# CIN tower kernel: part of the product tiles moved from VectorE to GpSimd, with the multiplicand held in PSUM and the semaphore scheme rebuilt

A Trainium2 kernel in raw Bass, reviewed for correctness before it was run.

## The reference

~~~python
import numpy as np
import jax
import jax.numpy as jnp
def _softmax(x, axis=-1):
    return jax.nn.softmax(x, axis=axis)
def _gelu(x):
    return jax.nn.gelu(x, approximate=True)
def _silu(x):
    return jax.nn.silu(x)
def _sigmoid(x):
    return jax.nn.sigmoid(x)
def _layernorm(x, axis=-1, eps=1e-05):
    m = jnp.mean(x, axis=axis, keepdims=True)
    v = jnp.var(x, axis=axis, keepdims=True)
    return (x - m) / jnp.sqrt(v + eps)
def _scatter_add(tgt, idx, src, axis=0):
    return tgt.at[idx].add(src)
def _segment_sum(src, seg, n):
    return jax.ops.segment_sum(src, seg, n)
kernel_name = 'mk_dlrm_tower_d1_rec_r8_dcca1a'
def setup_inputs(seed: int=0):
    np.random.seed(seed)
    _w = jnp.asarray
    def _rec_inputs():
        import jax
        import jax.numpy as jnp
        _tk = jax.random.key(seed)
        dense_ctx = jax.random.normal(jax.random.fold_in(_tk, 190), (1024, 16), jnp.float32)
        ids = jnp.stack([jax.random.randint(jax.random.fold_in(_tk, 200 + f), (1024,), 0, v, jnp.int32) for f, v in enumerate([12500, 1250, 12500, 125000, 12500, 1250, 1250, 1000, 1000, 1250, 12500, 12500, 125000, 125000, 1250, 12500, 12500, 125000, 1250, 1000, 1000, 125000, 125000, 125000, 125000, 1000, 12500, 125000, 12500, 1250, 125000, 1000])], axis=1)
        tbl_0 = 0.05 * jax.random.normal(jax.random.fold_in(_tk, 500 + 0), (12500, 16), jnp.float32)
        tbl_1 = 0.05 * jax.random.normal(jax.random.fold_in(_tk, 500 + 1), (1250, 16), jnp.float32)
        tbl_2 = 0.05 * jax.random.normal(jax.random.fold_in(_tk, 500 + 2), (12500, 16), jnp.float32)
        tbl_3 = 0.05 * jax.random.normal(jax.random.fold_in(_tk, 500 + 3), (125000, 16), jnp.float32)
        tbl_4 = 0.05 * jax.random.normal(jax.random.fold_in(_tk, 500 + 4), (12500, 16), jnp.float32)
        tbl_5 = 0.05 * jax.random.normal(jax.random.fold_in(_tk, 500 + 5), (1250, 16), jnp.float32)
        tbl_6 = 0.05 * jax.random.normal(jax.random.fold_in(_tk, 500 + 6), (1250, 16), jnp.float32)
        tbl_7 = 0.05 * jax.random.normal(jax.random.fold_in(_tk, 500 + 7), (1000, 16), jnp.float32)
        tbl_8 = 0.05 * jax.random.normal(jax.random.fold_in(_tk, 500 + 8), (1000, 16), jnp.float32)
        tbl_9 = 0.05 * jax.random.normal(jax.random.fold_in(_tk, 500 + 9), (1250, 16), jnp.float32)
        tbl_10 = 0.05 * jax.random.normal(jax.random.fold_in(_tk, 500 + 10), (12500, 16), jnp.float32)
        tbl_11 = 0.05 * jax.random.normal(jax.random.fold_in(_tk, 500 + 11), (12500, 16), jnp.float32)
        tbl_12 = 0.05 * jax.random.normal(jax.random.fold_in(_tk, 500 + 12), (125000, 16), jnp.float32)
        tbl_13 = 0.05 * jax.random.normal(jax.random.fold_in(_tk, 500 + 13), (125000, 16), jnp.float32)
        tbl_14 = 0.05 * jax.random.normal(jax.random.fold_in(_tk, 500 + 14), (1250, 16), jnp.float32)
        tbl_15 = 0.05 * jax.random.normal(jax.random.fold_in(_tk, 500 + 15), (12500, 16), jnp.float32)
        tbl_16 = 0.05 * jax.random.normal(jax.random.fold_in(_tk, 500 + 16), (12500, 16), jnp.float32)
        tbl_17 = 0.05 * jax.random.normal(jax.random.fold_in(_tk, 500 + 17), (125000, 16), jnp.float32)
        tbl_18 = 0.05 * jax.random.normal(jax.random.fold_in(_tk, 500 + 18), (1250, 16), jnp.float32)
        tbl_19 = 0.05 * jax.random.normal(jax.random.fold_in(_tk, 500 + 19), (1000, 16), jnp.float32)
        tbl_20 = 0.05 * jax.random.normal(jax.random.fold_in(_tk, 500 + 20), (1000, 16), jnp.float32)
        tbl_21 = 0.05 * jax.random.normal(jax.random.fold_in(_tk, 500 + 21), (125000, 16), jnp.float32)
        tbl_22 = 0.05 * jax.random.normal(jax.random.fold_in(_tk, 500 + 22), (125000, 16), jnp.float32)
        tbl_23 = 0.05 * jax.random.normal(jax.random.fold_in(_tk, 500 + 23), (125000, 16), jnp.float32)
        tbl_24 = 0.05 * jax.random.normal(jax.random.fold_in(_tk, 500 + 24), (125000, 16), jnp.float32)
        tbl_25 = 0.05 * jax.random.normal(jax.random.fold_in(_tk, 500 + 25), (1000, 16), jnp.float32)
        tbl_26 = 0.05 * jax.random.normal(jax.random.fold_in(_tk, 500 + 26), (12500, 16), jnp.float32)
        tbl_27 = 0.05 * jax.random.normal(jax.random.fold_in(_tk, 500 + 27), (125000, 16), jnp.float32)
        tbl_28 = 0.05 * jax.random.normal(jax.random.fold_in(_tk, 500 + 28), (12500, 16), jnp.float32)
        tbl_29 = 0.05 * jax.random.normal(jax.random.fold_in(_tk, 500 + 29), (1250, 16), jnp.float32)
        tbl_30 = 0.05 * jax.random.normal(jax.random.fold_in(_tk, 500 + 30), (125000, 16), jnp.float32)
        tbl_31 = 0.05 * jax.random.normal(jax.random.fold_in(_tk, 500 + 31), (1000, 16), jnp.float32)
        _rk = jax.random.fold_in(_tk, 7)
        W_top1 = 0.0693375 * jax.random.normal(jax.random.fold_in(_tk, 801), (208, 512), jnp.float32)
        W_top2 = 0.0441942 * jax.random.normal(jax.random.fold_in(_tk, 802), (512, 256), jnp.float32)
        W_top3 = 0.0625 * jax.random.normal(jax.random.fold_in(_tk, 803), (256, 1), jnp.float32)
        b_top1 = jnp.zeros((512,), jnp.float32)
        b_top2 = jnp.zeros((256,), jnp.float32)
        return (dense_ctx, ids, tbl_0, tbl_1, tbl_2, tbl_3, tbl_4, tbl_5, tbl_6, tbl_7, tbl_8, tbl_9, tbl_10, tbl_11, tbl_12, tbl_13, tbl_14, tbl_15, tbl_16, tbl_17, tbl_18, tbl_19, tbl_20, tbl_21, tbl_22, tbl_23, tbl_24, tbl_25, tbl_26, tbl_27, tbl_28, tbl_29, tbl_30, tbl_31, W_top1, b_top1, W_top2, b_top2, W_top3)
    dense_ctx, ids, tbl_0, tbl_1, tbl_2, tbl_3, tbl_4, tbl_5, tbl_6, tbl_7, tbl_8, tbl_9, tbl_10, tbl_11, tbl_12, tbl_13, tbl_14, tbl_15, tbl_16, tbl_17, tbl_18, tbl_19, tbl_20, tbl_21, tbl_22, tbl_23, tbl_24, tbl_25, tbl_26, tbl_27, tbl_28, tbl_29, tbl_30, tbl_31, W_top1, b_top1, W_top2, b_top2, W_top3 = _rec_inputs()
    def _L0_rec_setup():
        import jax, jax.numpy as jnp
        import numpy as np
        B, M, D = (2048, 32, 16)
        LAYERS = [64, 64, 64]
        key = jax.random.key(seed)
        ks = jax.random.split(key, 4)
        inp = {'embeddings': jax.random.normal(ks[0], (B, M, D), dtype=jnp.float32)}
        hk_1 = M
        for i, hk in enumerate(LAYERS):
            scale = (2.0 / (M * hk_1 + hk)) ** 0.5
            inp[f'W{i}'] = jax.random.normal(ks[i + 1], (M, hk_1, hk), dtype=jnp.float32) * scale
            hk_1 = hk
        return inp
    _L0_rec_all = _L0_rec_setup()
    _L0_rec_in = {k: v for k, v in _L0_rec_all.items() if k in ('W0', 'W1', 'W2')}
    del _L0_rec_all
    return {'dense_ctx': dense_ctx, 'ids': ids, 'tbl_0': tbl_0, 'tbl_1': tbl_1, 'tbl_2': tbl_2, 'tbl_3': tbl_3, 'tbl_4': tbl_4, 'tbl_5': tbl_5, 'tbl_6': tbl_6, 'tbl_7': tbl_7, 'tbl_8': tbl_8, 'tbl_9': tbl_9, 'tbl_10': tbl_10, 'tbl_11': tbl_11, 'tbl_12': tbl_12, 'tbl_13': tbl_13, 'tbl_14': tbl_14, 'tbl_15': tbl_15, 'tbl_16': tbl_16, 'tbl_17': tbl_17, 'tbl_18': tbl_18, 'tbl_19': tbl_19, 'tbl_20': tbl_20, 'tbl_21': tbl_21, 'tbl_22': tbl_22, 'tbl_23': tbl_23, 'tbl_24': tbl_24, 'tbl_25': tbl_25, 'tbl_26': tbl_26, 'tbl_27': tbl_27, 'tbl_28': tbl_28, 'tbl_29': tbl_29, 'tbl_30': tbl_30, 'tbl_31': tbl_31, 'W_top1': W_top1, 'b_top1': b_top1, 'W_top2': W_top2, 'b_top2': b_top2, 'W_top3': W_top3, 'L0_rec_W0': _L0_rec_in['W0'], 'L0_rec_W1': _L0_rec_in['W1'], 'L0_rec_W2': _L0_rec_in['W2']}
def reference(dense_ctx, ids, tbl_0, tbl_1, tbl_2, tbl_3, tbl_4, tbl_5, tbl_6, tbl_7, tbl_8, tbl_9, tbl_10, tbl_11, tbl_12, tbl_13, tbl_14, tbl_15, tbl_16, tbl_17, tbl_18, tbl_19, tbl_20, tbl_21, tbl_22, tbl_23, tbl_24, tbl_25, tbl_26, tbl_27, tbl_28, tbl_29, tbl_30, tbl_31, W_top1, b_top1, W_top2, b_top2, W_top3, L0_rec_W0, L0_rec_W1, L0_rec_W2):
    import jax
    import jax.numpy as jnp
    def _L0_rec_ref(embeddings, W0, W1, W2):
        import jax, jax.numpy as jnp
        import numpy as np
        B, M, D = (2048, 32, 16)
        LAYERS = [64, 64, 64]
        x0 = embeddings
        xk = x0
        outs = []
        for W in (W0, W1, W2):
            xk = jax.nn.relu(jnp.einsum('bmd,bhd,mhk->bkd', x0, xk, W))
            outs.append(jnp.sum(xk, axis=2))
        return jnp.concatenate(outs, axis=1)
    e = jnp.stack([tbl_0[ids[:, 0]], tbl_1[ids[:, 1]], tbl_2[ids[:, 2]], tbl_3[ids[:, 3]], tbl_4[ids[:, 4]], tbl_5[ids[:, 5]], tbl_6[ids[:, 6]], tbl_7[ids[:, 7]], tbl_8[ids[:, 8]], tbl_9[ids[:, 9]], tbl_10[ids[:, 10]], tbl_11[ids[:, 11]], tbl_12[ids[:, 12]], tbl_13[ids[:, 13]], tbl_14[ids[:, 14]], tbl_15[ids[:, 15]], tbl_16[ids[:, 16]], tbl_17[ids[:, 17]], tbl_18[ids[:, 18]], tbl_19[ids[:, 19]], tbl_20[ids[:, 20]], tbl_21[ids[:, 21]], tbl_22[ids[:, 22]], tbl_23[ids[:, 23]], tbl_24[ids[:, 24]], tbl_25[ids[:, 25]], tbl_26[ids[:, 26]], tbl_27[ids[:, 27]], tbl_28[ids[:, 28]], tbl_29[ids[:, 29]], tbl_30[ids[:, 30]], tbl_31[ids[:, 31]]], axis=1)
    z = _L0_rec_ref(e, L0_rec_W0, L0_rec_W1, L0_rec_W2)
    z = z.reshape(z.shape[0], -1)
    h = jnp.concatenate([z, dense_ctx], axis=1)
    h = jnp.maximum(h @ W_top1 + b_top1, 0.0)
    h = jnp.maximum(h @ W_top2 + b_top2, 0.0)
    y = h @ W_top3
    return y
_drawn_inputs = setup_inputs
def setup_inputs(seed=0):
    import zlib
    import numpy as np
    out = dict(_drawn_inputs(seed))
    spreads = {'b_top1': (0.0, 2.0), 'b_top2': (0.0, 0.8)}
    factors = {'tbl_0': 8.0,
     'tbl_1': 8.0,
     'tbl_2': 8.0,
     'tbl_3': 8.0,
     'tbl_4': 8.0,
     'tbl_5': 8.0,
     'tbl_6': 8.0,
     'tbl_7': 8.0,
     'tbl_8': 8.0,
     'tbl_9': 8.0,
     'tbl_10': 8.0,
     'tbl_11': 8.0,
     'tbl_12': 8.0,
     'tbl_13': 8.0,
     'tbl_14': 8.0,
     'tbl_15': 8.0,
     'tbl_16': 8.0,
     'tbl_17': 8.0,
     'tbl_18': 8.0,
     'tbl_19': 8.0,
     'tbl_20': 8.0,
     'tbl_21': 8.0,
     'tbl_22': 8.0,
     'tbl_23': 8.0,
     'tbl_24': 8.0,
     'tbl_25': 8.0,
     'tbl_26': 8.0,
     'tbl_27': 8.0,
     'tbl_28': 8.0,
     'tbl_29': 8.0,
     'tbl_30': 8.0,
     'tbl_31': 8.0,
     'L0_rec_W0': 3.626,
     'L0_rec_W1': 8.0,
     'L0_rec_W2': 8.0,
     'dense_ctx': 7.609}
    for name, (base, spread) in spreads.items():
        noise = np.random.default_rng([zlib.crc32(name.encode()), seed]).standard_normal(out[name].shape)
        drawn = base * np.exp(spread * noise) if base else spread * noise
        out[name] = jnp.asarray(drawn.astype(out[name].dtype))
    for name, factor in factors.items():
        out[name] = (out[name] * factor).astype(out[name].dtype)
    return out
~~~

## The kernel before

This version passed the check below.

~~~python
from contextlib import ExitStack
import concourse.bass as bass
from concourse import mybir
F32 = mybir.dt.float32
I32 = mybir.dt.int32
ALU = mybir.AluOpType
ACT = mybir.ActivationFunctionType
AX_X = mybir.AxisListType.X
P = 128
BATCH = 1024
FIELDS = 32
DIM = 16
MAPS = 64
DENSE = 16
HID1, HID2 = 512, 256
ROWS = [12500, 1250, 12500, 125000, 12500, 1250, 1250, 1000, 1000, 1250, 12500, 12500, 125000, 125000, 1250,
        12500, 12500, 125000, 1250, 1000, 1000, 125000, 125000, 125000, 125000, 1000, 12500, 125000, 12500,
        1250, 125000, 1000]
COLS = BATCH * DIM
HALF = 512
PAIR = 2 * HALF
STEPS = COLS // PAIR
STEP_B = BATCH // STEPS
HALF_B = STEP_B // 2
QUART = P // FIELDS
GATHERS = STEP_B // QUART
GROUP = 2
TILES = FIELDS * MAPS // P
GROUPS = TILES // GROUP
SHIFT_TILES = 4
SHIFT_GROUPS = SHIFT_TILES // GROUP
SCRATCH_ROWS = FIELDS + FIELDS // 2
RING = 3
PER_STEP = 2 * GROUPS + SHIFT_GROUPS
X0_LOADS = 16 * QUART * (1 + SHIFT_TILES)
def first(s):
    return isinstance(s, int) and s == 0
def cin_tower_kernel(nc, table, ids, id_offset, dense_t, w0_a, w0_b, w0_sq, w1, w2,
                     wt1_a, wt1_b, bt1, wt2, bt2, wt3, x0_rows, out):
    with ExitStack() as ctx:
        def sb(name, shape, dt=F32):
            return ctx.enter_context(nc.sbuf_tensor(name, shape, dt))
        def bank(name):
            return ctx.enter_context(nc.psum_tensor(name, [P, HALF], F32))
        def sem(name):
            return ctx.enter_context(nc.semaphore(name))
        ids_sb = sb("ids_sb", [P, BATCH // QUART], I32)
        off_sb = sb("off_sb", [P, GATHERS], I32)
        row_sb = sb("row_sb", [P, 2, GATHERS], I32)
        emb = sb("emb", [P, 2, GATHERS * DIM])
        w0a_sb = sb("w0a_sb", [P, SHIFT_TILES, MAPS])
        w0b_sb = sb("w0b_sb", [P, SHIFT_TILES, MAPS])
        w0s_sb = sb("w0s_sb", [P, SHIFT_TILES, MAPS])
        wsq_in = sb("wsq_in", [P, MAPS])
        wsq_sb = sb("wsq_sb", [P, MAPS])
        w1_sb = sb("w1_sb", [P, TILES, MAPS])
        w2_sb = sb("w2_sb", [P, TILES, MAPS])
        x0x4 = sb("x0x4", [P, PAIR])
        x0sh = sb("x0sh", [P, SHIFT_TILES, PAIR])
        x0bc = sb("x0bc", [P, TILES, PAIR])
        prod = sb("prod", [P, RING, GROUP, PAIR])
        squares = sb("squares", [P, PAIR])
        x1 = sb("x1", [P, PAIR])
        x2 = sb("x2", [P, PAIR])
        relu = sb("relu", [P, 3, HALF])
        z = sb("z", [P, 3, STEPS * HALF_B])
        zt_a = sb("zt_a", [P, BATCH])
        zt_b = sb("zt_b", [MAPS + DENSE, BATCH])
        wt1a_sb = sb("wt1a_sb", [P, HID1])
        wt1b_sb = sb("wt1b_sb", [MAPS + DENSE, HID1])
        wt2_sb = sb("wt2_sb", [P, HID1 // P, HID2])
        wt3_sb = sb("wt3_sb", [P, HID2 // P])
        bt1_sb = sb("bt1_sb", [P, HID1 // P])
        bt2_sb = sb("bt2_sb", [P, HID2 // P])
        h1 = x0bc[:, 0:2, :].rearrange("p a (b n) -> p (a b) n", b=2)
        h2 = x0bc[:, 2:3, :].rearrange("p a (b n) -> p (a b) n", b=2)
        y_sb = sb("y_sb", [1, BATCH])
        y0_ps, y1_ps, y2_ps = bank("y0_ps"), bank("y1_ps"), bank("y2_ps")
        mlp_ps = [bank(f"mlp_ps{i}") for i in range(4)]
        ids_in = sem("ids_in")
        weights_in = sem("weights_in")
        mlp_in = sem("mlp_in")
        gathered = [sem(f"gathered{i}") for i in range(2)]
        scratch_out = [sem(f"scratch_out{i}") for i in range(2)]
        x0_in = sem("x0_in")
        bc_in = [sem(f"bc_in{g}") for g in range(GROUPS)]
        w0_ready = sem("w0_ready")
        products = sem("products")
        products_used = sem("products_used")
        squared = sem("squared")
        squares_used = sem("squares_used")
        relu_done = [sem(f"relu{l}_done") for l in range(3)]
        spread_done = [sem(f"spread{l}_done") for l in range(2)]
        summed = [sem(f"summed{l}") for l in range(3)]
        zt_ready = sem("zt_ready")
        mlp_mm = sem("mlp_mm")
        mlp_act = sem("mlp_act")
        stored = sem("stored")
        def layer0_end(s):
            return SHIFT_GROUPS if first(s) else s * PER_STEP - (GROUPS - SHIFT_GROUPS)
        def layer1_end(s):
            return PER_STEP * s + SHIFT_GROUPS + GROUPS
        def layer2_end(s, last=False):
            return PER_STEP * s + SHIFT_GROUPS + PER_STEP - (SHIFT_GROUPS if last else 0)
        assert PER_STEP % RING == 0
        def slot0(s):
            return 0 if first(s) else (SHIFT_GROUPS + GROUPS) % RING
        SLOT1 = SHIFT_GROUPS % RING
        def slot2(last=False):
            return (SHIFT_GROUPS + GROUPS + (0 if last else SHIFT_GROUPS)) % RING
        block = ctx.enter_context(nc.Block())
        def cols(s):
            return bass.ds(s * PAIR, PAIR)
        @block.sync
        def _(sp):
            sp.dma_start(ids_sb[:], ids).then_inc(ids_in, 16)
            sp.dma_start(off_sb[:], id_offset).then_inc(ids_in, 16)
            for dst, src in ((w0a_sb, w0_a), (w0b_sb, w0_b), (wsq_in, w0_sq), (w1_sb, w1), (w2_sb, w2)):
                sp.dma_start(dst[:], src).then_inc(weights_in, 16)
            for dst, src in ((wt1a_sb[:], wt1_a), (wt1b_sb[:], wt1_b), (wt2_sb[:], wt2), (wt3_sb[:], wt3),
                             (bt1_sb[:], bt1), (bt2_sb[:], bt2), (zt_b[MAPS:, :], dense_t)):
                sp.dma_start(dst, src).then_inc(mlp_in, 16)
            def store_scratch(s, turn, n):
                sp.wait_ge(gathered[turn], n * 16 * GATHERS)
                sp.dma_start(x0_rows[0:FIELDS, cols(s)].rearrange("f (q c) -> f q c", q=QUART),
                             emb[:, turn, :]).then_inc(scratch_out[turn], 16)
                sp.dma_start(x0_rows[FIELDS:SCRATCH_ROWS, cols(s)].rearrange("f (q c) -> f q c", q=QUART),
                             emb[0:QUART * (SCRATCH_ROWS - FIELDS), turn, :]).then_inc(scratch_out[turn], 16)
            def load_x0(s):
                for g in range(QUART):
                    part = slice(FIELDS * g, FIELDS * (g + 1))
                    sp.dma_start(x0x4[part, :], x0_rows[0:FIELDS, cols(s)]).then_inc(x0_in, 16)
                    for t in range(SHIFT_TILES):
                        shift = QUART * t + g + 1
                        sp.dma_start(x0sh[part, t, :],
                                     x0_rows[shift:shift + FIELDS, cols(s)]).then_inc(x0_in, 16)
            def load_broadcast(s, g):
                view = x0_rows[0:FIELDS, cols(s)].rearrange("(g t h) c -> g h t c", t=GROUP, h=2)
                for h in range(2):
                    sp.dma_start(x0bc[MAPS * h:MAPS * (h + 1), GROUP * g:GROUP * (g + 1), :],
                                 view[g, h].unsqueeze(0).to_broadcast([MAPS, GROUP, PAIR])).then_inc(bc_in[g], 16)
            def step(s, turn, n):
                sp.wait_ge(scratch_out[turn], n * 32)
                sp.wait_ge(products_used, layer0_end(s))
                load_x0(s + 1)
                for g in range(GROUPS):
                    sp.wait_ge(products, layer2_end(s) - GROUPS + g + 1)
                    load_broadcast(s + 1, g)
            store_scratch(0, 0, 1)
            sp.wait_ge(scratch_out[0], 32)
            load_x0(0)
            for g in range(GROUPS):
                load_broadcast(0, g)
            store_scratch(1, 1, 1)
            store_scratch(2, 0, 2)
            step(0, 1, 1)
            with sp.Fori(0, (STEPS - 4) // 2) as i:
                store_scratch(i * 2 + 3, 1, i + 2)
                step(i * 2 + 1, 0, i + 2)
                store_scratch(i * 2 + 4, 0, i + 3)
                step(i * 2 + 2, 1, i + 2)
            store_scratch(STEPS - 1, 1, STEPS // 2)
            step(STEPS - 3, 0, STEPS // 2)
            step(STEPS - 2, 1, STEPS // 2)
            sp.wait_ge(mlp_act, 2 * (HID1 // P + HID2 // P + 1))
            sp.dma_start(out.rearrange("b o -> o b"), y_sb[:]).then_inc(stored, 16)
            sp.wait_ge(stored, 16)
        @block.gpsimd
        def _(pool):
            pool.wait_ge(ids_in, 32)
            def gather(s, turn, n, reuse=True):
                if reuse:
                    pool.wait_ge(scratch_out[turn], n * 32)
                pool.tensor_tensor(row_sb[:, turn, :], ids_sb[:, bass.ds(s * GATHERS, GATHERS)], off_sb[:],
                                   ALU.add)
                pool.drain()
                for n in range(GATHERS):
                    pool.indirect_dma_start(emb[:, turn, DIM * n:DIM * (n + 1)], None, table,
                                            bass.IndirectOffsetOnAxis(row_sb[:, turn, n:n + 1], 0)
                                            ).then_inc(gathered[turn], 16)
            def square(s):
                pool.wait_ge(x0_in, X0_LOADS * (s + 1))
                if not first(s):
                    pool.wait_ge(squares_used, s)
                pool.tensor_tensor(squares[:], x0x4[:], x0x4[:], ALU.mult).then_inc(squared, 1)
            gather(0, 0, 0, reuse=False)
            gather(1, 1, 0, reuse=False)
            square(0)
            gather(2, 0, 1)
            square(1)
            gather(3, 1, 1)
            with pool.Fori(1, STEPS // 2 - 1) as i:
                square(i * 2)
                gather(i * 2 + 2, 0, i + 1)
                square(i * 2 + 1)
                gather(i * 2 + 3, 1, i + 1)
            square(STEPS - 2)
            square(STEPS - 1)
        @block.vector
        def _(dve):
            dve.wait_ge(weights_in, 16 * 5)
            dve.tensor_tensor(w0s_sb[:], w0a_sb[:], w0b_sb[:], ALU.add).then_inc(w0_ready, 1)
            dve.tensor_scalar(wsq_sb[:], wsq_in[:], 1.0 / QUART, None, ALU.mult).then_inc(w0_ready, 1)
            dve.wait_ge(w0_ready, 1)
            own = slice(P - FIELDS, P)
            dve.tensor_copy(w0s_sb[own, SHIFT_TILES - 1, :], w0a_sb[own, SHIFT_TILES - 1, :]).then_inc(w0_ready, 1)
            def product(end, slot, left, right, fresh=False):
                if not fresh:
                    dve.wait_ge(products_used, end - RING)
                dve.tensor_tensor(prod[:, slot, :, :], left,
                                  right.unsqueeze(1).to_broadcast([P, GROUP, PAIR]), ALU.mult).then_inc(products, 1)
            def layer0(s):
                dve.wait_ge(x0_in, X0_LOADS * (s + 1))
                for g in range(SHIFT_GROUPS):
                    end = layer0_end(s) - SHIFT_GROUPS + g + 1
                    product(end, (slot0(s) + g) % RING, x0sh[:, GROUP * g:GROUP * (g + 1), :], x0x4[:], first(s))
            def layer(s, l, x, slot, end):
                dve.wait_ge(spread_done[l - 1], 4 * (s + 1))
                for g in range(GROUPS):
                    if l == 1:
                        dve.wait_ge(bc_in[g], 32 * (s + 1))
                    product(end - GROUPS + g + 1, (slot + g) % RING, x0bc[:, GROUP * g:GROUP * (g + 1), :], x[:],
                            first(s) and l == 1 and SHIFT_GROUPS + g < RING)
            def sums(s, l):
                dve.wait_ge(relu_done[l], s + 1)
                dve.tensor_reduce(z[:, l, bass.ds(s * HALF_B, HALF_B)],
                                  relu[:, l, :].rearrange("p (b d) -> p b d", d=DIM), AX_X,
                                  ALU.add).then_inc(summed[l], 1)
            def step(s, last=False):
                layer(s, 1, x1, SLOT1, layer1_end(s))
                sums(s, 0)
                if not first(s):
                    sums(s - 1, 2)
                if not last:
                    layer0(s + 1)
                layer(s, 2, x2, slot2(last), layer2_end(s, last))
                sums(s, 1)
            layer0(0)
            step(0)
            with dve.Fori(1, STEPS - 1) as s:
                step(s)
            step(STEPS - 1, last=True)
            sums(STEPS - 1, 2)
            for l in range(3):
                dve.wait_ge(summed[l], STEPS)
            for l, dst in enumerate((zt_a[0:MAPS, :], zt_a[MAPS:P, :], zt_b[0:MAPS, :])):
                halves = dst.rearrange("p (s h b) -> p s h b", h=2, b=HALF_B)
                for h in range(2):
                    dve.tensor_copy(halves[:, :, h, :],
                                    z[MAPS * h:MAPS * (h + 1), l, :].rearrange("p (s b) -> p s b", b=HALF_B)
                                    ).then_inc(zt_ready, 1)
        @block.scalar
        def _(act):
            def finish(s, l, ps, x=None, x_read=None):
                if x is not None:
                    if x_read is not None:
                        act.wait_ge(products, x_read)
                    for h in range(2):
                        for copy in range(2):
                            act.activation(x[MAPS * copy:MAPS * (copy + 1), HALF * h:HALF * (h + 1)],
                                           ps[MAPS * h:MAPS * (h + 1), :], ACT.Relu).then_inc(spread_done[l], 1)
                if not first(s):
                    act.wait_ge(summed[l], s)
                act.activation(relu[:, l, :], ps[:], ACT.Relu).then_inc(relu_done[l], 1)
            def step(s, last=False):
                act.wait_ge(products_used, layer1_end(s))
                finish(s, 1, y1_ps, x2, None if first(s) else layer2_end(s - 1))
                if not last:
                    act.wait_ge(products_used, layer0_end(s + 1))
                    finish(s + 1, 0, y0_ps, x1, layer1_end(s))
                act.wait_ge(products_used, layer2_end(s, last))
                finish(s, 2, y2_ps)
            act.wait_ge(products_used, layer0_end(0))
            finish(0, 0, y0_ps, x1)
            step(0)
            with act.Fori(1, STEPS - 1) as s:
                step(s)
            step(STEPS - 1, last=True)
            act.wait_ge(mlp_in, 16 * 7)
            n = 0
            for c in range(2):
                for j in range(HID1 // P):
                    n += 1
                    act.wait_ge(mlp_mm, n)
                    act.activation(h1[:, j, :], mlp_ps[(n - 1) % 4][:], ACT.Relu,
                                   bias=bt1_sb[:, j:j + 1]).then_inc(mlp_act, 1)
                for j in range(HID2 // P):
                    n += 1
                    act.wait_ge(mlp_mm, n)
                    act.activation(h2[:, j, :], mlp_ps[(n - 1) % 4][:], ACT.Relu,
                                   bias=bt2_sb[:, j:j + 1]).then_inc(mlp_act, 1)
                n += 1
                act.wait_ge(mlp_mm, n)
                act.activation(y_sb[:, HALF * c:HALF * (c + 1)], mlp_ps[(n - 1) % 4][0:1, :],
                               ACT.Copy).then_inc(mlp_act, 1)
        @block.tensor
        def _(pe):
            def contract(ps, w, moving, first, final):
                for h in range(2):
                    last = pe.matmul(ps[MAPS * h:MAPS * (h + 1), :], w, moving[:, HALF * h:HALF * (h + 1)],
                                     start=first, stop=final)
                return last
            def groups(end, slot, count, ps, w, start):
                for g in range(count):
                    pe.wait_ge(products, end - count + g + 1)
                    for t in range(GROUP):
                        last = contract(ps, w[:, GROUP * g + t, :], prod[:, (slot + g) % RING, t, :],
                                        start and g == 0 and t == 0, g == count - 1 and t == GROUP - 1)
                    last.then_inc(products_used, 1)
            def layer0(s):
                if not first(s):
                    pe.wait_ge(spread_done[0], 4 * s)
                    pe.wait_ge(relu_done[0], s)
                pe.wait_ge(squared, s + 1)
                contract(y0_ps, wsq_sb[:], squares[:], True, False).then_inc(squares_used, 1)
                groups(layer0_end(s), slot0(s), SHIFT_GROUPS, y0_ps, w0s_sb, False)
            def layer(s, l, ps, w, slot, end):
                if not first(s):
                    if l == 1:
                        pe.wait_ge(spread_done[1], 4 * s)
                    pe.wait_ge(relu_done[l], s)
                groups(end, slot, GROUPS, ps, w, True)
            def step(s, last=False):
                layer(s, 1, y1_ps, w1_sb, SLOT1, layer1_end(s))
                if not last:
                    layer0(s + 1)
                layer(s, 2, y2_ps, w2_sb, slot2(last), layer2_end(s, last))
            pe.wait_ge(w0_ready, 3)
            pe.wait_ge(weights_in, 16 * 5)
            layer0(0)
            step(0)
            with pe.Fori(1, STEPS - 1) as s:
                step(s)
            step(STEPS - 1, last=True)
            pe.wait_ge(zt_ready, 6)
            pe.wait_ge(mlp_in, 16 * 7)
            n = 0
            def target():
                if n >= 4:
                    pe.wait_ge(mlp_act, n - 3)
                return mlp_ps[n % 4]
            for c in range(2):
                b = slice(HALF * c, HALF * (c + 1))
                for j in range(HID1 // P):
                    ps = target()
                    out_f = slice(P * j, P * (j + 1))
                    pe.matmul(ps[:], wt1a_sb[:, out_f], zt_a[:, b], start=True, stop=False)
                    pe.matmul(ps[:], wt1b_sb[:, out_f], zt_b[:, b], start=False, stop=True).then_inc(mlp_mm, 1)
                    n += 1
                for j in range(HID2 // P):
                    ps = target()
                    pe.wait_ge(mlp_act, n - j)
                    for k in range(HID1 // P):
                        last = pe.matmul(ps[:], wt2_sb[:, k, P * j:P * (j + 1)], h1[:, k, :], start=k == 0,
                                         stop=k == HID1 // P - 1)
                    last.then_inc(mlp_mm, 1)
                    n += 1
                ps = target()
                pe.wait_ge(mlp_act, n)
                for k in range(HID2 // P):
                    last = pe.matmul(ps[0:1, :], wt3_sb[:, k:k + 1], h2[:, k, :], start=k == 0,
                                     stop=k == HID2 // P - 1)
                last.then_inc(mlp_mm, 1)
                n += 1
def kernel(**inputs):
    import numpy as np
    import concourse.bacc as bacc
    from concourse.bass_utils import run_bass_kernel_spmd
    get = {k: np.asarray(v) for k, v in inputs.items()}
    w0 = get["L0_rec_W0"]
    m = np.arange(FIELDS)
    shift = QUART * np.arange(SHIFT_TILES)[None, None, :] + np.arange(QUART)[:, None, None] + 1
    other = (m[None, :, None] + shift) % FIELDS
    own = np.broadcast_to(m[None, :, None], other.shape)
    offsets = np.concatenate([[0], np.cumsum(ROWS)[:-1]]).astype(np.int32)
    def rows_of(w):
        return w.reshape(TILES, P, MAPS).transpose(1, 0, 2)
    arrays = {
        "table": np.concatenate([get[f"tbl_{f}"] for f in range(FIELDS)], axis=0),
        "ids": get["ids"].T.reshape(FIELDS, STEPS, QUART, GATHERS).transpose(0, 2, 1, 3).reshape(P, -1),
        "id_offset": np.repeat(offsets, QUART)[:, None].repeat(GATHERS, axis=1),
        "dense_t": get["dense_ctx"].T,
        "w0_a": w0[own, other].reshape(P, SHIFT_TILES, MAPS),
        "w0_b": w0[other, own].reshape(P, SHIFT_TILES, MAPS),
        "w0_sq": np.tile(w0[m, m], (QUART, 1)),
        "w1": rows_of(get["L0_rec_W1"]),
        "w2": rows_of(get["L0_rec_W2"]),
        "wt1_a": get["W_top1"][0:P],
        "wt1_b": get["W_top1"][P:],
        "bt1": get["b_top1"].reshape(HID1 // P, P).T,
        "wt2": get["W_top2"].reshape(HID1 // P, P, HID2).transpose(1, 0, 2),
        "bt2": get["b_top2"].reshape(HID2 // P, P).T,
        "wt3": get["W_top3"].reshape(HID2 // P, P).T,
    }
    arrays = {k: np.ascontiguousarray(a) for k, a in arrays.items()}
    nc = bacc.Bacc("TRN2", target_bir_lowering=False, num_devices=1)
    args = [nc.dram_tensor(k, a.shape, mybir.dt.from_np(a.dtype), kind="ExternalInput").ap()
            for k, a in arrays.items()]
    x0_rows = nc.dram_tensor("x0_rows", [SCRATCH_ROWS, COLS], F32, kind="Internal").ap()
    out = nc.dram_tensor("out", [BATCH, 1], F32, kind="ExternalOutput").ap()
    cin_tower_kernel(nc, *args, x0_rows, out)
    r = run_bass_kernel_spmd(nc, [arrays], core_ids=[0])
    return r.results[0]["out"]
~~~

## The change

The change divides the outer-product work of CIN layers 1 and 2: VectorE keeps 13 of the 16 tiles and GpSimd multiplies the last three into `pool_prod`. VectorE's multiplicand moves to PSUM (`x1_ps`, `x2_ps`), so each VectorE product has one SBUF input and stays off the read port it shares with GpSimd. ScalarE copies the multiplicand back to SBUF (`x1_sb`, `x2_sb`) for GpSimd, and places x0 in `x1_ps` for layer 0. The gathers are split around the GpSimd products, the ring grows to four slots, and the MLP reuses the new PSUM banks.

~~~diff
--- before.py
+++ after.py
@@ -25,13 +25,17 @@
 QUART = P // FIELDS
 GATHERS = STEP_B // QUART
 GROUP = 2
 TILES = FIELDS * MAPS // P
-GROUPS = TILES // GROUP
+POOL_TILES = 3
+GROUPS = -(-(TILES - POOL_TILES) // GROUP)
+GROUP_TILES = [range(GROUP * g, min(GROUP * (g + 1), TILES - POOL_TILES)) for g in range(GROUPS)]
+POOL_RANGE = range(TILES - POOL_TILES, TILES)
 SHIFT_TILES = 4
 SHIFT_GROUPS = SHIFT_TILES // GROUP
+SHIFT_RANGES = [range(GROUP * g, GROUP * (g + 1)) for g in range(SHIFT_GROUPS)]
 SCRATCH_ROWS = FIELDS + FIELDS // 2
-RING = 3
+RING = 4
 PER_STEP = 2 * GROUPS + SHIFT_GROUPS
 X0_LOADS = 16 * QUART * (1 + SHIFT_TILES)
 def first(s):
     return isinstance(s, int) and s == 0
@@ -59,10 +63,11 @@
         x0sh = sb("x0sh", [P, SHIFT_TILES, PAIR])
         x0bc = sb("x0bc", [P, TILES, PAIR])
         prod = sb("prod", [P, RING, GROUP, PAIR])
         squares = sb("squares", [P, PAIR])
-        x1 = sb("x1", [P, PAIR])
-        x2 = sb("x2", [P, PAIR])
+        pool_prod = sb("pool_prod", [P, POOL_TILES, PAIR])
+        x1_sb = sb("x1_sb", [P, PAIR])
+        x2_sb = sb("x2_sb", [P, PAIR])
         relu = sb("relu", [P, 3, HALF])
         z = sb("z", [P, 3, STEPS * HALF_B])
         zt_a = sb("zt_a", [P, BATCH])
         zt_b = sb("zt_b", [MAPS + DENSE, BATCH])
@@ -75,23 +80,30 @@
         h1 = x0bc[:, 0:2, :].rearrange("p a (b n) -> p (a b) n", b=2)
         h2 = x0bc[:, 2:3, :].rearrange("p a (b n) -> p (a b) n", b=2)
         y_sb = sb("y_sb", [1, BATCH])
         y0_ps, y1_ps, y2_ps = bank("y0_ps"), bank("y1_ps"), bank("y2_ps")
-        mlp_ps = [bank(f"mlp_ps{i}") for i in range(4)]
+        x1_ps = ctx.enter_context(nc.psum_tensor("x1_ps", [P, 2, HALF], F32))
+        x2_ps = ctx.enter_context(nc.psum_tensor("x2_ps", [P, 2, HALF], F32))
+        mlp_ps = [x1_ps[:, 0, :], x1_ps[:, 1, :], x2_ps[:, 0, :], x2_ps[:, 1, :]]
         ids_in = sem("ids_in")
         weights_in = sem("weights_in")
         mlp_in = sem("mlp_in")
         gathered = [sem(f"gathered{i}") for i in range(2)]
         scratch_out = [sem(f"scratch_out{i}") for i in range(2)]
         x0_in = sem("x0_in")
         bc_in = [sem(f"bc_in{g}") for g in range(GROUPS)]
+        bc_pool_in = sem("bc_pool_in")
         w0_ready = sem("w0_ready")
         products = sem("products")
         products_used = sem("products_used")
+        pool_products = sem("pool_products")
+        pool_products_used = sem("pool_products_used")
+        x0_placed = sem("x0_placed")
         squared = sem("squared")
         squares_used = sem("squares_used")
         relu_done = [sem(f"relu{l}_done") for l in range(3)]
         spread_done = [sem(f"spread{l}_done") for l in range(2)]
+        copied = [sem(f"copied{l}") for l in range(2)]
         summed = [sem(f"summed{l}") for l in range(3)]
         zt_ready = sem("zt_ready")
         mlp_mm = sem("mlp_mm")
         mlp_act = sem("mlp_act")
@@ -133,25 +145,31 @@
                     for t in range(SHIFT_TILES):
                         shift = QUART * t + g + 1
                         sp.dma_start(x0sh[part, t, :],
                                      x0_rows[shift:shift + FIELDS, cols(s)]).then_inc(x0_in, 16)
-            def load_broadcast(s, g):
-                view = x0_rows[0:FIELDS, cols(s)].rearrange("(g t h) c -> g h t c", t=GROUP, h=2)
+            def load_broadcast(s, tiles, arrived):
+                view = x0_rows[0:FIELDS, cols(s)].rearrange("(t h) c -> h t c", h=2)
+                a, b = tiles[0], tiles[-1] + 1
                 for h in range(2):
-                    sp.dma_start(x0bc[MAPS * h:MAPS * (h + 1), GROUP * g:GROUP * (g + 1), :],
-                                 view[g, h].unsqueeze(0).to_broadcast([MAPS, GROUP, PAIR])).then_inc(bc_in[g], 16)
+                    sp.dma_start(x0bc[MAPS * h:MAPS * (h + 1), a:b, :],
+                                 view[h, a:b].unsqueeze(0).to_broadcast([MAPS, b - a, PAIR])).then_inc(arrived, 16)
             def step(s, turn, n):
                 sp.wait_ge(scratch_out[turn], n * 32)
                 sp.wait_ge(products_used, layer0_end(s))
                 load_x0(s + 1)
                 for g in range(GROUPS):
                     sp.wait_ge(products, layer2_end(s) - GROUPS + g + 1)
-                    load_broadcast(s + 1, g)
+                    load_broadcast(s + 1, GROUP_TILES[g], bc_in[g])
+                    if g == GROUPS // 2:
+                        sp.wait_ge(pool_products, s * 2 + 2)
+                        load_broadcast(s + 1, POOL_RANGE, bc_pool_in)
             store_scratch(0, 0, 1)
             sp.wait_ge(scratch_out[0], 32)
             load_x0(0)
             for g in range(GROUPS):
-                load_broadcast(0, g)
+                load_broadcast(0, GROUP_TILES[g], bc_in[g])
+                if g == 1:
+                    load_broadcast(0, POOL_RANGE, bc_pool_in)
             store_scratch(1, 1, 1)
             store_scratch(2, 0, 2)
             step(0, 1, 1)
             with sp.Fori(0, (STEPS - 4) // 2) as i:
@@ -167,74 +185,94 @@
             sp.wait_ge(stored, 16)
         @block.gpsimd
         def _(pool):
             pool.wait_ge(ids_in, 32)
-            def gather(s, turn, n, reuse=True):
+            def rows(s, turn, n, reuse=True):
                 if reuse:
                     pool.wait_ge(scratch_out[turn], n * 32)
-                pool.tensor_tensor(row_sb[:, turn, :], ids_sb[:, bass.ds(s * GATHERS, GATHERS)], off_sb[:],
-                                   ALU.add)
+                pool.tensor_tensor(row_sb[:, turn, :], ids_sb[:, bass.ds(s * GATHERS, GATHERS)], off_sb[:], ALU.add)
                 pool.drain()
-                for n in range(GATHERS):
+            def gather(turn, part):
+                for n in range(GATHERS)[part]:
                     pool.indirect_dma_start(emb[:, turn, DIM * n:DIM * (n + 1)], None, table,
                                             bass.IndirectOffsetOnAxis(row_sb[:, turn, n:n + 1], 0)
                                             ).then_inc(gathered[turn], 16)
             def square(s):
                 pool.wait_ge(x0_in, X0_LOADS * (s + 1))
                 if not first(s):
                     pool.wait_ge(squares_used, s)
                 pool.tensor_tensor(squares[:], x0x4[:], x0x4[:], ALU.mult).then_inc(squared, 1)
-            gather(0, 0, 0, reuse=False)
-            gather(1, 1, 0, reuse=False)
+            def layer(s, l, x):
+                pool.wait_ge(copied[l - 1], s + 1)
+                if l == 1:
+                    pool.wait_ge(bc_pool_in, 32 * (s + 1))
+                if not (first(s) and l == 1):
+                    pool.wait_ge(pool_products_used, s * 2 + l - 1)
+                pool.tensor_tensor(pool_prod[:], x0bc[:, POOL_RANGE[0]:, :],
+                                   x[:].unsqueeze(1).to_broadcast([P, POOL_TILES, PAIR]),
+                                   ALU.mult).then_inc(pool_products, 1)
+            def step(s, turn=None, n=None):
+                layer(s, 1, x1_sb)
+                if not (isinstance(s, int) and s == STEPS - 1):
+                    square(s + 1)
+                if turn is not None:
+                    rows(s + 3, turn, n)
+                    gather(turn, slice(0, GATHERS // 2))
+                layer(s, 2, x2_sb)
+                if turn is not None:
+                    gather(turn, slice(GATHERS // 2, GATHERS))
+            rows(0, 0, 0, reuse=False)
+            gather(0, slice(None))
+            rows(1, 1, 0, reuse=False)
+            gather(1, slice(None))
             square(0)
-            gather(2, 0, 1)
-            square(1)
-            gather(3, 1, 1)
-            with pool.Fori(1, STEPS // 2 - 1) as i:
-                square(i * 2)
-                gather(i * 2 + 2, 0, i + 1)
-                square(i * 2 + 1)
-                gather(i * 2 + 3, 1, i + 1)
-            square(STEPS - 2)
-            square(STEPS - 1)
+            rows(2, 0, 1)
+            gather(0, slice(None))
+            step(0, 1, 1)
+            with pool.Fori(0, (STEPS - 4) // 2) as i:
+                step(i * 2 + 1, 0, i + 2)
+                step(i * 2 + 2, 1, i + 2)
+            for s in range(STEPS - 3, STEPS):
+                step(s)
         @block.vector
         def _(dve):
             dve.wait_ge(weights_in, 16 * 5)
             dve.tensor_tensor(w0s_sb[:], w0a_sb[:], w0b_sb[:], ALU.add).then_inc(w0_ready, 1)
             dve.tensor_scalar(wsq_sb[:], wsq_in[:], 1.0 / QUART, None, ALU.mult).then_inc(w0_ready, 1)
             dve.wait_ge(w0_ready, 1)
             own = slice(P - FIELDS, P)
             dve.tensor_copy(w0s_sb[own, SHIFT_TILES - 1, :], w0a_sb[own, SHIFT_TILES - 1, :]).then_inc(w0_ready, 1)
-            def product(end, slot, left, right, fresh=False):
+            def product(end, slot, tiles, left, right, fresh=False):
                 if not fresh:
                     dve.wait_ge(products_used, end - RING)
-                dve.tensor_tensor(prod[:, slot, :, :], left,
-                                  right.unsqueeze(1).to_broadcast([P, GROUP, PAIR]), ALU.mult).then_inc(products, 1)
+                right = right[:].rearrange("p h c -> p (h c)").unsqueeze(1).to_broadcast([P, len(tiles), PAIR])
+                dve.tensor_tensor(prod[:, slot, 0:len(tiles), :], left[:, tiles[0]:tiles[-1] + 1, :], right,
+                                  ALU.mult).then_inc(products, 1)
             def layer0(s):
-                dve.wait_ge(x0_in, X0_LOADS * (s + 1))
+                dve.wait_ge(x0_placed, s + 1)
                 for g in range(SHIFT_GROUPS):
                     end = layer0_end(s) - SHIFT_GROUPS + g + 1
-                    product(end, (slot0(s) + g) % RING, x0sh[:, GROUP * g:GROUP * (g + 1), :], x0x4[:], first(s))
+                    product(end, (slot0(s) + g) % RING, range(GROUP * g, GROUP * (g + 1)), x0sh, x1_ps, first(s))
             def layer(s, l, x, slot, end):
                 dve.wait_ge(spread_done[l - 1], 4 * (s + 1))
                 for g in range(GROUPS):
                     if l == 1:
                         dve.wait_ge(bc_in[g], 32 * (s + 1))
-                    product(end - GROUPS + g + 1, (slot + g) % RING, x0bc[:, GROUP * g:GROUP * (g + 1), :], x[:],
+                    product(end - GROUPS + g + 1, (slot + g) % RING, GROUP_TILES[g], x0bc, x,
                             first(s) and l == 1 and SHIFT_GROUPS + g < RING)
             def sums(s, l):
                 dve.wait_ge(relu_done[l], s + 1)
                 dve.tensor_reduce(z[:, l, bass.ds(s * HALF_B, HALF_B)],
                                   relu[:, l, :].rearrange("p (b d) -> p b d", d=DIM), AX_X,
                                   ALU.add).then_inc(summed[l], 1)
             def step(s, last=False):
-                layer(s, 1, x1, SLOT1, layer1_end(s))
+                layer(s, 1, x1_ps, SLOT1, layer1_end(s))
                 sums(s, 0)
                 if not first(s):
                     sums(s - 1, 2)
                 if not last:
                     layer0(s + 1)
-                layer(s, 2, x2, slot2(last), layer2_end(s, last))
+                layer(s, 2, x2_ps, slot2(last), layer2_end(s, last))
                 sums(s, 1)
             layer0(0)
             step(0)
             with dve.Fori(1, STEPS - 1) as s:
@@ -250,29 +288,39 @@
                                     z[MAPS * h:MAPS * (h + 1), l, :].rearrange("p (s b) -> p s b", b=HALF_B)
                                     ).then_inc(zt_ready, 1)
         @block.scalar
         def _(act):
-            def finish(s, l, ps, x=None, x_read=None):
+            def place_x0(s):
+                act.wait_ge(x0_in, X0_LOADS * (s + 1))
+                if not first(s):
+                    act.wait_ge(products, layer1_end(s - 1))
+                act.activation(x1_ps[:].rearrange("p h c -> p (h c)"), x0x4[:], ACT.Copy).then_inc(x0_placed, 1)
+            def finish(s, l, ps, x=None, x_sb=None):
                 if x is not None:
-                    if x_read is not None:
-                        act.wait_ge(products, x_read)
                     for h in range(2):
                         for copy in range(2):
-                            act.activation(x[MAPS * copy:MAPS * (copy + 1), HALF * h:HALF * (h + 1)],
+                            act.activation(x[MAPS * copy:MAPS * (copy + 1), h, :],
                                            ps[MAPS * h:MAPS * (h + 1), :], ACT.Relu).then_inc(spread_done[l], 1)
+                    act.wait_ge(spread_done[l], 4 * (s + 1))
+                    act.activation(x_sb[:], x[:].rearrange("p h c -> p (h c)"), ACT.Copy).then_inc(copied[l], 1)
                 if not first(s):
                     act.wait_ge(summed[l], s)
                 act.activation(relu[:, l, :], ps[:], ACT.Relu).then_inc(relu_done[l], 1)
             def step(s, last=False):
+                if not last:
+                    place_x0(s + 1)
                 act.wait_ge(products_used, layer1_end(s))
-                finish(s, 1, y1_ps, x2, None if first(s) else layer2_end(s - 1))
+                act.wait_ge(pool_products_used, s * 2 + 1)
+                finish(s, 1, y1_ps, x2_ps, x2_sb)
                 if not last:
                     act.wait_ge(products_used, layer0_end(s + 1))
-                    finish(s + 1, 0, y0_ps, x1, layer1_end(s))
+                    finish(s + 1, 0, y0_ps, x1_ps, x1_sb)
                 act.wait_ge(products_used, layer2_end(s, last))
+                act.wait_ge(pool_products_used, s * 2 + 2)
                 finish(s, 2, y2_ps)
+            place_x0(0)
             act.wait_ge(products_used, layer0_end(0))
-            finish(0, 0, y0_ps, x1)
+            finish(0, 0, y0_ps, x1_ps, x1_sb)
             step(0)
             with act.Fori(1, STEPS - 1) as s:
                 step(s)
             step(STEPS - 1, last=True)
@@ -281,14 +329,14 @@
             for c in range(2):
                 for j in range(HID1 // P):
                     n += 1
                     act.wait_ge(mlp_mm, n)
-                    act.activation(h1[:, j, :], mlp_ps[(n - 1) % 4][:], ACT.Relu,
+                    act.activation(h1[:, j, :], mlp_ps[(n - 1) % 4], ACT.Relu,
                                    bias=bt1_sb[:, j:j + 1]).then_inc(mlp_act, 1)
                 for j in range(HID2 // P):
                     n += 1
                     act.wait_ge(mlp_mm, n)
-                    act.activation(h2[:, j, :], mlp_ps[(n - 1) % 4][:], ACT.Relu,
+                    act.activation(h2[:, j, :], mlp_ps[(n - 1) % 4], ACT.Relu,
                                    bias=bt2_sb[:, j:j + 1]).then_inc(mlp_act, 1)
                 n += 1
                 act.wait_ge(mlp_mm, n)
                 act.activation(y_sb[:, HALF * c:HALF * (c + 1)], mlp_ps[(n - 1) % 4][0:1, :],
@@ -299,28 +347,32 @@
                 for h in range(2):
                     last = pe.matmul(ps[MAPS * h:MAPS * (h + 1), :], w, moving[:, HALF * h:HALF * (h + 1)],
                                      start=first, stop=final)
                 return last
-            def groups(end, slot, count, ps, w, start):
-                for g in range(count):
-                    pe.wait_ge(products, end - count + g + 1)
-                    for t in range(GROUP):
-                        last = contract(ps, w[:, GROUP * g + t, :], prod[:, (slot + g) % RING, t, :],
-                                        start and g == 0 and t == 0, g == count - 1 and t == GROUP - 1)
+            def groups(end, slot, tiles, ps, w, start, final):
+                for g, group in enumerate(tiles):
+                    pe.wait_ge(products, end - len(tiles) + g + 1)
+                    for t in group:
+                        last = contract(ps, w[:, t, :], prod[:, (slot + g) % RING, t - group[0], :],
+                                        start and t == 0, final and t == tiles[-1][-1])
                     last.then_inc(products_used, 1)
             def layer0(s):
                 if not first(s):
                     pe.wait_ge(spread_done[0], 4 * s)
                     pe.wait_ge(relu_done[0], s)
                 pe.wait_ge(squared, s + 1)
                 contract(y0_ps, wsq_sb[:], squares[:], True, False).then_inc(squares_used, 1)
-                groups(layer0_end(s), slot0(s), SHIFT_GROUPS, y0_ps, w0s_sb, False)
+                groups(layer0_end(s), slot0(s), SHIFT_RANGES, y0_ps, w0s_sb, False, True)
             def layer(s, l, ps, w, slot, end):
                 if not first(s):
                     if l == 1:
                         pe.wait_ge(spread_done[1], 4 * s)
                     pe.wait_ge(relu_done[l], s)
-                groups(end, slot, GROUPS, ps, w, True)
+                groups(end, slot, GROUP_TILES, ps, w, True, False)
+                pe.wait_ge(pool_products, s * 2 + l)
+                for t in POOL_RANGE:
+                    last = contract(ps, w[:, t, :], pool_prod[:, t - POOL_RANGE[0], :], False, t == TILES - 1)
+                last.then_inc(pool_products_used, 1)
             def step(s, last=False):
                 layer(s, 1, y1_ps, w1_sb, SLOT1, layer1_end(s))
                 if not last:
                     layer0(s + 1)
@@ -343,16 +395,16 @@
                 b = slice(HALF * c, HALF * (c + 1))
                 for j in range(HID1 // P):
                     ps = target()
                     out_f = slice(P * j, P * (j + 1))
-                    pe.matmul(ps[:], wt1a_sb[:, out_f], zt_a[:, b], start=True, stop=False)
-                    pe.matmul(ps[:], wt1b_sb[:, out_f], zt_b[:, b], start=False, stop=True).then_inc(mlp_mm, 1)
+                    pe.matmul(ps, wt1a_sb[:, out_f], zt_a[:, b], start=True, stop=False)
+                    pe.matmul(ps, wt1b_sb[:, out_f], zt_b[:, b], start=False, stop=True).then_inc(mlp_mm, 1)
                     n += 1
                 for j in range(HID2 // P):
                     ps = target()
                     pe.wait_ge(mlp_act, n - j)
                     for k in range(HID1 // P):
-                        last = pe.matmul(ps[:], wt2_sb[:, k, P * j:P * (j + 1)], h1[:, k, :], start=k == 0,
+                        last = pe.matmul(ps, wt2_sb[:, k, P * j:P * (j + 1)], h1[:, k, :], start=k == 0,
                                          stop=k == HID1 // P - 1)
                     last.then_inc(mlp_mm, 1)
                     n += 1
                 ps = target()
~~~

## The check

The check is the build for the chip, then a run in the instruction-level simulator with its race detector on. The run must end, and the outputs must be finite and agree with the reference within bounds. The ways it can end:

A. it passes
B. a data race: two accesses to the same memory (SBUF, PSUM or DRAM) that nothing orders, a PSUM bank conflict among them
C. a semaphore race: a wait that different increments can meet, or an increment or clear that is not ordered with a wait and can change what the wait sees
D. deadlock or hang: instructions wait on each other for ever, whether the build finds the cycle, the simulator stops, or the run times out
E. NaN or inf turns up in an output or on the way
F. wrong values: finite, but they differ from the reference by more than the check allows
G. a read of memory that was never written or still holds another tile's data, or an access out of bounds
H. the build refuses the kernel: no space, an operand or instruction that the hardware rules do not allow, or a check of the builder such as low-precision accumulation
I. the chip stops the program with an error

## The review, before the run

**Constants.** GROUPS = 7, with the last group holding only tile 12. PER_STEP = 16, RING = 4, and 16 % 4 = 0. Products run 1–2, 3–9, 10–11, 12–18, then repeat every 16. This matches `layer0_end` = 16s−5, `layer1_end` = 16s+9 and `layer2_end` = 16s+18 (16s+16 in the last step). The slots 0/1, 2 and 3 (1 when last) equal the zero-based product index mod 4.

**Space.** SBUF comes to about 191,200 bytes per partition, which fits. PSUM uses 3 + 2 + 2 = 7 banks.

**x1_ps and x2_ps: ordering of writes.**
- `place_x0(s+1)` waits `products >= layer1_end(s)`, so VectorE has finished reading `x1_ps`.
- The layer-0 spread follows `products_used >= layer0_end(s+1)`, so the layer-0 reads are done.
- The spread into `x2_ps` follows `products_used >= layer1_end(s)`, which lies past `layer2_end(s-1)`.
- `place_x0` overwrites what ScalarE's own earlier copy read. Only program order on that engine stands between the two.

**x1_ps and x2_ps: concurrent readers (least trusted).** After the four spreads, ScalarE does `act.wait_ge(spread_done[l], 4 * (s + 1))`. It then reads both banks with `act.activation(x_sb[:], x[:].rearrange(...), ACT.Copy)`.

VectorE's `layer` passes the same threshold, `dve.wait_ge(spread_done[l - 1], 4 * (s + 1))`, and reads the same two banks in `product`. One event releases both engines. `copied[l]` goes only to GpSimd, and VectorE never waits on it.

In steady state the copy takes roughly 1 µs and the first product roughly 2 µs. They can overlap on all four quadrants of banks 3–4, and again on banks 5–6.

Two reads are not a value hazard. However, the Trainium skill's PSUM page counts a ScalarE read and a VectorE read of one bank and quadrant as a collision that returns wrong data. A detector that treats PSUM by bank will report this pair; one that needs a write will not. The earlier version never read PSUM from VectorE, so its pass says nothing here.

**x1_sb and x2_sb.** ScalarE rewrites them only after `pool_products_used >= 2s+1`, so GpSimd's earlier reads are finished. GpSimd waits `copied[l-1] >= s+1` first. Safe.

**pool_prod.** GpSimd waits `pool_products_used >= 2s+l-1` and TensorE waits `pool_products >= 2s+l`. Each is incremented twice per step. Safe.

**x0bc.** Tiles 13–15 are reloaded after `pool_products >= 2s+2`. The other groups are reloaded after their own layer-2 product. Each arrival semaphore gains 32 per step, and no later load is issued before the earlier wait was met. h1 and h2 alias tiles 0–2 only.

**x0x4 and x0sh.** Reload waits `products_used >= layer0_end(s)`. This follows `x0_placed` and `squared` transitively, so ScalarE's and GpSimd's reads are covered.

**Gathers.** `rows(s+3)` runs in steps 0–12 and reaches row block 15. Turn/n pairs match the stores: rows(3) waits 32 on turn 1, rows(4) waits 64 on turn 0. The second half runs after layer 2 of the step, and SP's `store_scratch(s+3)` comes after SP's `step(s)`.

**Deadlock.** Following SP, GpSimd, ScalarE, VectorE and TensorE through steps s−2 to s gives no cycle. `place_x0(s+1)` needs only x0 loads and layer-1 products, neither of which needs ScalarE's later work.

**TensorE groups.** In layers 1 and 2 `start` is true only at tile 0 and `stop` only at tile 15; layer 0 starts with the squares. The y banks are released by `spread_done` and `relu_done`.

**MLP banks.** TensorE has already waited for the final `pool_products` (after `copied`) and for `zt_ready`, so reuse of `x1_ps` and `x2_ps` is ordered.

**Layouts and numerics.** The `(t h) c -> h t c` view gives row 2t+h, as before. Accumulation order is unchanged, all in fp32. ScalarE and VectorE accesses spanning two banks look legal.

A: 0.28, B: 0.59, C: 0.02, D: 0.03, E: 0.01, F: 0.02, G: 0.01, H: 0.03, I: 0.01
Forecast: B

## The result

The version failed with a data race.

~~~text
PsumBankConflict: PSUM bank conflict (core 0): DVE READ(x1_ps) and the earlier Activation READ(x1_ps) both use PSUM bank 3, partitions 0-31, and nothing orders them: the earlier instruction is Activation instruction #6 and engine DVE is only synchronized with Activation instructions through #5. Two engines may not access one 2048-byte PSUM bank within the same 32-partition quadrant at the same time, reads included and whether or not their bytes overlap (here partitions 0-127 on Activation and 0-127 on DVE): the bank is one single-ported RAM per partition and the hardware does not arbitrate. On trn2 the NEFF runs to completion and NRT reports TRAINIUM_NC_ERROR_TYPE_PSUM_COLLISION (NRT_EXEC_COMPLETED_WITH_ERR, code 1004), a colliding read can return corrupted data and a colliding Activation or DVE write is mostly dropped; measured for every pairing of a PE write, an Activation read or write and a DVE read or write in one block, clean across quadrants and across banks. Order the two with a semaphore wait, or put them on different banks. (neuron-cc's scheduler fences such pairs, in a pass concourse does not run; Tile serializes the accesses to each PSUM bank.)
Prior Instruction I-1286 : ACT Activation wait:S[spread0_done]>=4 out=[dt.float32@x1_sb_set:[[1024, 128], [1, 1024]]] in=[dt.float32@x1_ps_set:[[1024, 128], [1, 1024]], 0, 1, 0] func=ActivationFunctionType.Copy  update:S[copied0]++1
Current Instruction I-1061 : DVE TensorTensor wait:S[bc_in0]>=32 out=[dt.float32@prod_set+4096:[[8192, 128], [1, 2048]]] in=[dt.float32@x0bc_set:[[16384, 128], [1, 2048]], dt.float32@x1_ps_set:[[1024, 128], [0, 2], [1, 1024]]] op=AluOpType.mult  update:S[products]++1
~~~

## The repair

A later version passed the same check. Against the failing version:

~~~diff
--- before.py
+++ after.py
@@ -65,8 +65,8 @@
         prod = sb("prod", [P, RING, GROUP, PAIR])
         squares = sb("squares", [P, PAIR])
         pool_prod = sb("pool_prod", [P, POOL_TILES, PAIR])
-        x1_sb = sb("x1_sb", [P, PAIR])
-        x2_sb = sb("x2_sb", [P, PAIR])
+        x1_sb = sb("x1_sb", [P, 2, HALF])
+        x2_sb = sb("x2_sb", [P, 2, HALF])
         relu = sb("relu", [P, 3, HALF])
         z = sb("z", [P, 3, STEPS * HALF_B])
         zt_a = sb("zt_a", [P, BATCH])
@@ -202,13 +202,13 @@
                     pool.wait_ge(squares_used, s)
                 pool.tensor_tensor(squares[:], x0x4[:], x0x4[:], ALU.mult).then_inc(squared, 1)
             def layer(s, l, x):
-                pool.wait_ge(copied[l - 1], s + 1)
+                pool.wait_ge(copied[l - 1], 4 * (s + 1))
                 if l == 1:
                     pool.wait_ge(bc_pool_in, 32 * (s + 1))
                 if not (first(s) and l == 1):
                     pool.wait_ge(pool_products_used, s * 2 + l - 1)
                 pool.tensor_tensor(pool_prod[:], x0bc[:, POOL_RANGE[0]:, :],
-                                   x[:].unsqueeze(1).to_broadcast([P, POOL_TILES, PAIR]),
+                                   x[:].rearrange("p h c -> p (h c)").unsqueeze(1).to_broadcast([P, POOL_TILES, PAIR]),
                                    ALU.mult).then_inc(pool_products, 1)
             def step(s, turn=None, n=None):
                 layer(s, 1, x1_sb)
@@ -296,12 +296,11 @@
                 act.activation(x1_ps[:].rearrange("p h c -> p (h c)"), x0x4[:], ACT.Copy).then_inc(x0_placed, 1)
             def finish(s, l, ps, x=None, x_sb=None):
                 if x is not None:
-                    for h in range(2):
-                        for copy in range(2):
-                            act.activation(x[MAPS * copy:MAPS * (copy + 1), h, :],
-                                           ps[MAPS * h:MAPS * (h + 1), :], ACT.Relu).then_inc(spread_done[l], 1)
-                    act.wait_ge(spread_done[l], 4 * (s + 1))
-                    act.activation(x_sb[:], x[:].rearrange("p h c -> p (h c)"), ACT.Copy).then_inc(copied[l], 1)
+                    for to, done in ((x, spread_done[l]), (x_sb, copied[l])):
+                        for h in range(2):
+                            for copy in range(2):
+                                act.activation(to[MAPS * copy:MAPS * (copy + 1), h, :],
+                                               ps[MAPS * h:MAPS * (h + 1), :], ACT.Relu).then_inc(done, 1)
                 if not first(s):
                     act.wait_ge(summed[l], s)
                 act.activation(relu[:, l, :], ps[:], ACT.Relu).then_inc(relu_done[l], 1)
@@ -357,15 +356,12 @@
                     last.then_inc(products_used, 1)
             def layer0(s):
                 if not first(s):
-                    pe.wait_ge(spread_done[0], 4 * s)
                     pe.wait_ge(relu_done[0], s)
                 pe.wait_ge(squared, s + 1)
                 contract(y0_ps, wsq_sb[:], squares[:], True, False).then_inc(squares_used, 1)
                 groups(layer0_end(s), slot0(s), SHIFT_RANGES, y0_ps, w0s_sb, False, True)
             def layer(s, l, ps, w, slot, end):
                 if not first(s):
-                    if l == 1:
-                        pe.wait_ge(spread_done[1], 4 * s)
                     pe.wait_ge(relu_done[l], s)
                 groups(end, slot, GROUP_TILES, ps, w, True, False)
                 pe.wait_ge(pool_products, s * 2 + l)
~~~

## Which parts matter

Each of these was run through the same check:

- the repair without its part at lines 360 to 360 (from `pe.wait_ge(spread_done[0], 4 * s)`) of the failing version: passed the check
- the repair without its part at lines 367 to 368 (from `if l == 1:`) of the failing version: passed the check
- only the part of the repair at lines 68 to 69 (from `x1_sb = sb("x1_sb", [P, PAIR])`) of the failing version: was refused by the build ("ValueError: Cannot broadcast to fewer dimensions /   line 186, in cin_tower_kernel: @block.gpsimd /   line 230, in _: step(0, 1, 1)")
- only the part of the repair at lines 211 to 211 (from `x[:].unsqueeze(1).to_broadcast([P, POOL_TILES, PAIR]),`) of the failing version: was refused by the build ("ValueError: Input dims and shape must have the same length. input_dims = [["p"], ["h"], ["c"]], input_shape = [128, 1024] /   line 186, in cin_tower_kernel: @block.gpsimd /   line 230, in _: step(0, 1, 1)")
- only the part of the repair at lines 299 to 304 (from `for h in range(2):`) of the failing version: was refused by the build ("IndexError: too many indices for AP: access pattern is 2-dimensional, but 3 were indexed /   line 452, in kernel: cin_tower_kernel(nc, *args, x0_rows, out) /   line 290, in cin_tower_kernel: @block.scalar")
- the repair without its part at lines 68 to 69 (from `x1_sb = sb("x1_sb", [P, PAIR])`) of the failing version: was refused by the build ("ValueError: Input dims and shape must have the same length. input_dims = [["p"], ["h"], ["c"]], input_shape = [128, 1024] /   line 186, in cin_tower_kernel: @block.gpsimd /   line 230, in _: step(0, 1, 1)")

## Why

**The fault.** ScalarE and VectorE read the same PSUM banks after the same event, and nothing orders the two reads. In `finish`, ScalarE spreads the activated layer into `x` with four activations, each adding one to `spread_done[l]`. It then runs `act.wait_ge(spread_done[l], 4 * (s + 1))` and `act.activation(x_sb[:], x[:].rearrange("p h c -> p (h c)"), ACT.Copy).then_inc(copied[l], 1)`, which reads both banks of `x1_ps` or `x2_ps`.

VectorE's `layer` waits `dve.wait_ge(spread_done[l - 1], 4 * (s + 1))`, the same semaphore and threshold. Its `product` then reads the same banks as `right`. The copy signals only `copied[l]`, on which only GpSimd waits.

**How the message arises.** ScalarE's first six activations are `place_x0(0)` (#1), the four spreads (#2 to #5) and the copy (#6). `spread0_done` reaches 4 at #5, so VectorE is ordered through #5 and not with #6, as the tool says.

The VectorE instruction waits on `bc_in0` for 32 and writes `prod` at offset 4096. A ring slot holds 2 × 1024 = 2048 elements, so this is slot 2, which is `SLOT1`. It is group 0 of layer 1 with s = 0, in the straight-line `step(0)`. Bank 3 is the first bank of `x1_ps`, after the three `y` banks.

**What removes it.** The repair replaces the copy out of `x` (lines 299 to 304) with a second set of four `ACT.Relu` activations. These write `x_sb` straight from the `y` bank in `ps`. In the CIN steps ScalarE then no longer reads `x1_ps` or `x2_ps` (it reads those banks only later, as `mlp_ps`); its spreads write them before `spread_done` reaches its threshold. The conflicting access is gone, so this is a cure and not a silenced check. The self-wait on `spread_done` also goes, because the new activations do not read what the spreads wrote.

The extra reads of the `y` banks stay ordered before TensorE's next writes. They precede the `relu_done[l]` activation on ScalarE, and TensorE still waits on `relu_done`. The check accepted this.

**Supporting lines.**
- The new shape of `x1_sb` and `x2_sb` (lines 68 to 69) and the `rearrange` in GpSimd's product (line 211) serve the new writes by half. The runs show the dependence: each of these and lines 299 to 304 alone was refused by the build, and the repair without lines 68 to 69 was refused too.
- The new threshold `pool.wait_ge(copied[l - 1], 4 * (s + 1))` follows from four increments per layer instead of one. Keeping the old threshold was not run; by the code, GpSimd could then start before all four pieces of `x_sb` were written.

**Lines that do not matter.** Removing TensorE's two `spread_done` waits (line 360 and lines 367 to 368) is cleanup. The repair passed with either removal left out. `relu_done` comes later on ScalarE and covers the spreads.

**Not settled.** Because of the build refusals, no run isolates lines 299 to 304; that they are the cure follows from the code and the message. The `x2_ps` pair has the same structure, but the tool stopped at `x1_ps`. A smaller change, making VectorE wait on `copied[l - 1] >= s + 1`, should also order the reads at the cost of delaying VectorE; it was not run.

## On a chip

Yes, whenever the two reads overlap. The Trainium skill's PSUM page reports that a ScalarE read and a VectorE read of one bank and quadrant raised the collision error in every measured execute, and that colliding reads mostly return wrong data while the run still finishes with status 1004. The code releases both engines on the same `spread_done` count, so overlap is likely, but this kernel was not measured on a chip.

## The review in hindsight

The review was right in both cause and letter. The deciding step was to place ScalarE's `act.wait_ge(spread_done[l], 4 * (s + 1))` beside VectorE's wait on the same semaphore and count: "One event releases both engines. `copied[l]` goes only to GpSimd, and VectorE never waits on it." It then named banks 3–4 as the place of overlap, and the tool reported bank 3.

Its hesitation on this pair was whether the detector would count two reads: "A detector that treats PSUM by bank will report this pair; one that needs a write will not." The rule it had just cited counts two reads as a collision, so the doubt concerned the checker and not the kernel. The tool applies the bank rule with "reads included". Noting that the earlier version never read PSUM from VectorE was also useful, since it showed that the earlier pass gave no cover for the new pair.

## What to carry to other kernels

When a buffer moves from SBUF to PSUM, list every engine that touches each bank and find an order for every pair, two reads included. A semaphore that says the data is written orders each reader after the writer, but it does not order two readers released by the same count. If a second engine needs its own copy, having the writer produce it from the original source removes that shared read, as the passing repair did; the added reads of the source then need an order against its next writer.
